# A change to a kernel

A Trainium2 kernel in raw Bass. Each change is traced through the code before it is run; then its result is given, and at the end why.

## The kernel

This version passes the check below. Parts that the changes do not touch are left out, as marked.

~~~python
import concourse.bass as bass
import concourse.mybir as mybir
F32 = mybir.dt.float32
F16 = mybir.dt.float16
I32 = mybir.dt.int32
U32 = mybir.dt.uint32
U8 = mybir.dt.uint8
ALU = mybir.AluOpType
ACT = mybir.ActivationFunctionType
AX = mybir.AxisListType
P = 128
NB, TOK, D = 8, 512, 512
NT = TOK // P
NC = D // P
CTX = 64
HEADS, HD = 16, 32
HPT = P // HD
HID = 2048
NH = HID // P
NE, NG, INTER, TOPK = 32, 8, 192, 8
GR = NG * INTER
NR = GR // P
Y_SCALE = 1024.0
W_TOP = 2.0 ** 14
A_TOP = 2.0 ** 15
P_SCALE = 2.0 ** 14
# ... lines 27 to 29 left out
class Signal:
    def __init__(self, sem):
        self.sem, self.n = sem, 0
class Queue:
# ... lines 34 to 41 left out
    def play(self, eng):
        seen = {}
        for waits, fn, sig, inc in self.steps:
            for s, v in waits:
                if seen.get(s, 0) < v:
                    eng.wait_ge(s.sem, v)
                    seen[s] = v
            ins = fn(eng)
            if sig is not None:
                ins.then_inc(sig.sem, inc)
# ... lines 52 to 57 left out
class Slot:
    def __init__(self, ap):
        self.ap, self.ready, self.free = ap, [], []
def build(nc, x_in, ctx_in, mask_in, gx_in, gf_in, wq, wg, bg, wkv, wo, w1, b1, w2, b2,
          gw, gup, dnp, mg, dom, xa, xb, out, stack):
    def sem(name):
        return Signal(stack.enter_context(nc.semaphore(name)))
    PE, ACTQ, DVE, POOL, SP = (Queue() for _ in range(5))
    KB = 256
    arena = stack.enter_context(nc.sbuf_tensor("arena", [P, 207 * KB], F32))
    def at(kb, words, dt=F32, parts=P):
        o = int(round(kb * KB))
        v = arena[0:parts, o:o + words]
        return v if dt == F32 else v.bitcast(dt)
    def pair(kb, k, n):
        w = k * n // 2
        r = "p (k n) -> p k n"
        return (at(kb, w, F16).rearrange(r, k=k),
                at(kb + w / KB, w, F16).rearrange(r, k=k))
    w1T = pair(0, NC, HID)
    w2T = pair(32, NH, D)
    wkvT = at(0, NC * 2 * D).rearrange("p (c n) -> p c n", c=NC)
    ctxT = at(16, NC * NB * CTX).rearrange("p (c n) -> p c n", c=NC)
    phik = at(24, D)
    expk = at(26, D)
    vaug = [at(28 + 3 * i, NC * 132).rearrange("p (j n) -> p j n", j=NC) for i in range(2)]
    ctxn = at(36, 4 * D).rearrange("p (t n) -> p t n", t=4)
    silu_s = [Slot(at(2 * i, TOK)) for i in range(3)]
    prod_s = [Slot(at(6 + 2 * i, TOK)) for i in range(3)]
    mact_s = [Slot(at(12 + 2 * i, TOK)) for i in range(3)]
# ... lines 88 to 94 stand in the diff
    dnT = pair(112, NR, D)
    xv = [at(k, NT * D).rearrange("p (t n) -> p t n", t=NT) for k in (136, 144, 128)]
    x_slots = [Slot(v) for v in xv]
    yT_slots = [Slot(pair(152, NC, TOK)), Slot(pair(160, NC, TOK))]
    yn_s = [Slot(at(168 + 2 * i, D)) for i in range(2)]
    h_s = [Slot(at(172 + 2 * i, TOK)) for i in range(2)]
    hh_s = [Slot(pair(176 + 2 * i, 1, TOK)) for i in range(3)]
    stg = [Slot(at(182 + 2 * i, D)) for i in range(4)]
    top = [190.0]
    def small(words, dt=F32):
        o = top[0]
        top[0] += (words + 7) // 8 * 8 / KB
        assert top[0] <= 207
# ... lines 108 to 117 stand in the diff
    junk = chi
    craw = at(182, D)
    cT = [at(184 + i / 2, NC * CTX // 2, F16).rearrange("p (c s) -> p c s", c=NC) for i in range(2)]
    sco = at(185, NT * CTX).rearrange("p (t s) -> p t s", t=NT)
    pcat = at(186, NT * P // 2, F16).rearrange("p (t s) -> p t s", t=NT)
    pT = at(187, TOK // 2, F16)
    wTs = [at(188 + i, TOK // 2, F16) for i in range(2)]
    prob = at(185, NT * NE).rearrange("p (t s) -> p t s", t=NT)
    prep = at(185.5, NT * NE).rearrange("p (t s) -> p t s", t=NT)
    wcat = small(NT * P // 2, F16).rearrange("p (t s) -> p t s", t=NT)
    onehot = small(GR // 2, F16)
    invg = small(NE)
    diag = small(NE)
    bgT, b1T = small(NC), small(NH)
    invq, invgt, inv1, invga, invup, invgw = (small(n) for n in (NC, NC, NH, NR, NR, 1))
# ... lines 133 to 135 left out
    wsq = small(64)
    wbnd = small(64)
    gains = small(4)
    tanhg = small(4)
    stats = small(NT * 6).rearrange("p (t s) -> p t s", t=NT)
    mv = small(NT * 2).rearrange("p (t s) -> p t s", t=NT)
    vs, rs, nhalf = small(NT), small(NT), small(NT)
# ... lines 143 to 148 left out
    sc = {k: small(1) for k in
          ("mo", "m2", "md", "mc", "mv", "b1", "bg", "bu", "so", "s2", "sd", "sc", "to", "t1", "td",
           "kd", "c_o", "c_2", "c_d", "u0", "u1", "u2")}
    mgi = small(1, I32)
    mgf = small(1)
    domt = small(NG, I32)
    bank = [Slot(stack.enter_context(nc.psum_tensor(f"bank{i}", [P, 512], F32))) for i in range(8)]
    ring = {"banks": list(range(8)), "at": 0}
    def next_bank():
        b = bank[ring["banks"][ring["at"] % len(ring["banks"])]]
        ring["at"] += 1
        return b
    def block4(b):
        return b.ap[:, :].rearrange("p (c n) -> p c n", c=NC)
    s_const, s_constp = sem("s_const"), sem("s_constp")
    s_in = sem("s_in")
    s_xl = [sem(f"s_xl{i}") for i in range(3)]
# ... lines 166 to 172 stand in the diff
    p = {k: sem("pe_" + k) for k in ("ln", "w", "proj", "kv", "nd", "at", "out", "h", "soft", "route", "cx")}
    def pe_tr(outap, inap, idn, sig=None, after=()):
        return PE(lambda e: e.transpose(outap, inap, idn), sig, after)
    def pe_mm(outap, l, r, start, stop, sig=None, after=()):
        return PE(lambda e: e.matmul(outap, l, r, start=start, stop=stop), sig, after)
    def v_ts(o, i, s1, s2, op0, op1, sig, after=(), q=None):
        if s2 is None:
            return (q or DVE)(lambda e: e.tensor_scalar(o, i, s1, None, op0), sig, after)
        return (q or DVE)(lambda e: e.tensor_scalar(o, i, s1, s2, op0, op1), sig, after)
    def v_tt(o, i, j, op, sig, after=(), q=None):
        return (q or DVE)(lambda e: e.tensor_tensor(o, i, j, op), sig, after)
    def v_stt(o, i, s, j, op0, op1, sig, after=()):
        return DVE(lambda e: e.scalar_tensor_tensor(out=o, in0=i, scalar=s, in1=j, op0=op0, op1=op1), sig, after)
    def v_red(o, i, op, sig, after=(), absolute=False):
        return DVE(lambda e: e.tensor_reduce(o, i, AX.X, op, apply_absolute_value=absolute), sig, after)
    def v_rec(o, i, sig, after=()):
        return DVE(lambda e: e.reciprocal(o, i), sig, after)
    def v_cp(o, i, sig, after=()):
        return DVE(lambda e: e.tensor_copy(o, i), sig, after)
    def act(o, i, f, sig, after=(), bias=None, scale=1.0, accum=None):
        kw = {}
        if bias is not None:
            kw["bias"] = bias
        if accum is not None:
            kw["accum_out"] = accum
        return ACTQ(lambda e: e.activation(o, i, f, scale=scale, **kw), sig, after)
    def load(o, i, sig, after=(), slow=False):
        return SP(lambda e: e.dma_start(o, i, allow_slow_non_contiguous=slow), sig, after, 16)
# ... lines 201 to 220 left out
    def load_x(slot, src, b, after=()):
        i = x_slots.index(slot)
        v = src[b].rearrange("(t p) n -> p t n", p=P)
        slot.ready = load(slot.ap[:, :, :], v, s_xl[i], [slot.free, after])
        slot.free = []
    def store_x(slot, dst, b):
        i = x_slots.index(slot)
        v = dst[b].rearrange("(t p) n -> p t n", p=P)
        e = SP(lambda e: e.dma_start(v, slot.ap[:, :, :]), s_xs[i], [slot.ready], 16)
        slot.free = [e]
        return e
    def ln_stats(x):
        ev = []
        for t in range(NT):
            e = DVE(lambda e, t=t: e.bn_stats(stats[:, t, :], x.ap[:, t, :]), d["ln"], [x.ready])
# ... lines 236 to 245 stand in the diff
                       p["ln"] if c == NC - 1 else None, [e, b.free, e_id])
        yn.free = [e2]
        cols = slice(t * P, (t + 1) * P)
        hi, lo = yT.ap[0][:, :, cols], yT.ap[1][:, :, cols]
# ... lines 250 to 275 stand in the diff
        b = next_bank()
        for c in range(NC):
            e = pe_tr(block4(b)[:, c, :], slot.ap[:, c * P:(c + 1) * P], ident,
                      p["w"] if c == NC - 1 else None, [slot.ready, b.free, e_id])
        slot.free = [e]
        return b, e
    def stage_load(i, segs, zero=False):
        slot = stg[i % 4]
        ev = slot.free
        if zero:
            ev = [POOL(lambda e: e.memset(slot.ap, 0.0), g["w"], [slot.free])]
        for dst, src in segs(slot.ap):
            slot.ready = load(dst, src, s_stg[i % 4], ev)
        slot.free = []
    def row_groups(nt, segs, dst, inv, squares=None, zero=False, done=None):
# ... lines 291 to 293 left out
        for t in range(nt):
            k = slice(c0 + t, c0 + t + 1)
            def pre(i, t=t, k=k):
                slot = stg[i % 4]
                e = v_red(wmax[:, k], slot.ap, ALU.max, d["w"], [slot.ready], absolute=True)
                e = v_ts(wpow[:, k].bitcast(U32), wmax[:, k].bitcast(U32), EXP_BITS, None,
                         ALU.bitwise_and, None, d["w"], [e])
                e = v_ts(wpow[:, k], wpow[:, k], TINY, None, ALU.max, None, d["w"], [e])
                e = v_rec(wrec[:, k], wpow[:, k], d["w"], [e])
                v_ts(inv[:, t:t + 1], wpow[:, k], 1.0 / (W_TOP * Y_SCALE), None, ALU.mult, None, d["w"])
                e = v_ts(slot.ap, slot.ap, wrec[:, k], W_TOP, ALU.mult, ALU.mult, g["w"], [e], q=POOL)
# ... lines 305 to 311 stand in the diff
                slot.free = [e] + slot.sq
                e = split_group(b, *dst(t), e, None)
                if t == nt - 1 and done is not None:
                    done(e, slot.sq)
            groups.append([lambda i, t=t: stage_load(i, lambda s: segs(t, s), zero), pre, post])
        return c0
    def max_groups(n, segs, name, more=None):
# ... lines 319 to 321 left out
        for t in range(n):
            def pre(i, t=t):
                slot = stg[i % 4]
                e = v_red(wmax[:, c0 + t:c0 + t + 1], slot.ap, ALU.max, d["w"], [slot.ready], absolute=True)
                slot.free = [e]
# ... lines 327 to 332 left out
            groups.append([lambda i, t=t: stage_load(i, lambda s: segs(t, s)), pre, lambda i: None])
    def all_max(ap, after):
        return POOL(lambda e: e.partition_all_reduce(ap, ap, P, bass.bass_isa.ReduceOp.max), g["s"], [after])
    def pow2_scale(o, m, after):
        e = v_ts(sc["u0"].bitcast(U32), m.bitcast(U32), EXP_BITS, None, ALU.bitwise_and, None, d["s"], after)
        e = v_ts(sc["u0"], sc["u0"], TINY, None, ALU.max, None, d["s"], [e])
        e = v_rec(sc["u1"], sc["u0"], d["s"], [e])
        return v_ts(o, sc["u1"], W_TOP, None, ALU.mult, None, d["s"], [e])
    def col_groups(n, segs, dst, scale, done=None):
        for t in range(n):
            def post(i, t=t):
                slot = stg[i % 4]
                b, e = turn_group(slot)
                e = split_group(b, *dst(t), e, scale)
                if t == n - 1 and done is not None:
# ... lines 348 to 364 stand in the diff
                    groups[pipe["load"]][0](pipe["load"])
                    pipe["load"] += 1
    def weights_until(n):
        while pipe["post"] < n:
            weights(1)
    def rows_of(w):
        return lambda t, s: [(s, w[t * P:(t + 1) * P, :])]
    def to_cols(wT):
        return lambda t: (wT[0][:, :, t * P:(t + 1) * P], wT[1][:, :, t * P:(t + 1) * P])
    def squares_bound(names, c0, n, inv, bias=None):
        k = slice(c0, c0 + n)
        def done(e, sq):
            e = v_ts(wbnd[:, k], inv[:, 0:n], Y_SCALE, None, ALU.mult, None, d["s"], [e, sq, s_last("w")])
            e = v_tt(wbnd[:, k], wbnd[:, k], wbnd[:, k], ALU.mult, d["s"], [e])
            e = v_tt(wbnd[:, k], wbnd[:, k], wsq[:, k], ALU.mult, d["s"], [e])
            e = v_ts(wbnd[:, k], wbnd[:, k], NORM2, TINY, ALU.mult, ALU.max, d["s"], [e])
            if bias is not None:
                e2 = v_tt(wsq[:, k], bias, bias, ALU.mult, d["s"], [e, e_small])
# ... lines 383 to 392 left out
    x_slots[0].ready = []
    load_x(x_slots[0], x_in, 0)
    row_groups(NC, rows_of(wq), to_cols(wqT), invq)
    row_groups(NC, rows_of(wg), to_cols(wgT), invgt)
    n_qg = len(groups)
    weights(1)
    bcast = lambda v: v.partition_broadcast(P)
# ... lines 400 to 406 stand in the diff
    load(mgi[NE:2 * NE, :], mg.rearrange("(e o) -> e o", o=1), s_in)
    e_small = load(domt[0:1, :], dom.rearrange("(o g) -> o g", o=1), s_in)
    e_ctx = load(ctxn, ctx_in.rearrange("b s n -> (b s) n").rearrange("(t p) n -> p t n", p=P), s_ctx)
# ... lines 410 to 416 stand in the diff
        e_oh = v_ts(onehot[0:2 * NE, gg * INTER:(gg + 1) * INTER], ones[0:2 * NE, :], mgf[0:2 * NE, :], float(gg),
                    ALU.mult, ALU.is_equal, d["c"], [e_mgf, e_cst])
    def project(wT, tiles, yT, sig, step=None):
        b = next_bank()
        n = 0
        for h, l in ((0, 0), (0, 1), (1, 0)):
            for c in range(NC):
                e = pe_mm(b.ap[:, :], wT[l][:, c, tiles * P:(tiles + 1) * P], yT.ap[h][:, c, :],
                          n == 0, n == 3 * NC - 1, sig if n == 3 * NC - 1 else None,
                          [yT.ready, b.free, w_ready[id(wT)]] if n == 0 else ())
                n += 1
        b.ready = [e]
        return b, e
    w_ready = {}
    def weights_done(wT):
        w_ready[id(wT)] = [(d["w"], d["w"].n), (a["w"], a["w"].n)]
    kv_ready = {}
    def make_kv():
# ... lines 435 to 455 left out
        for t in range(4):
# ... lines 457 to 477 left out
            for half in range(2):
                for jj in range(0, NC, 2):
# ... lines 480 to 485 left out
                    e2 = v_tt(kvs[:, 2 * t + half, jj:jj + 2, :], b.ap[:, 0:264].rearrange("p (j n) -> p j n", j=2),
# ... lines 487 to 496 left out
    s_kvl = [sem(f"s_kvl{i}") for i in range(2)]
    phi_free, tg_free = [], []
    phi_ready, tg_ready = {}, {}
    def q_tile(b, j):
        bk, e = project(wqT, j, yT_slots[0], p["proj"])
        hm, hr = h_s[0], h_s[1]
        e1 = v_ts(hm.ap, bk.ap[:, :], 0.0, None, ALU.min, None, d["q"], [e, hm.free])
        e2 = act(hr.ap, bk.ap[:, :], ACT.Relu, a["q"], [e1, hr.free], scale=invq[:, j:j + 1])
        e3 = act(phi[:, j, :], hm.ap, ACT.Exp, a["q"], [e1, phi_free], scale=invq[:, j:j + 1])
        bk.free = [e1, e2]
        hm.free = [e3]
        e4 = v_tt(phi[:, j, :], phi[:, j, :], hr.ap, ALU.add, g["q"], [e3, e2], q=POOL)
        hr.free = [e4]
        phi_ready[j] = e4
    def gate_tile(b, j):
        bk, e = project(wgT, j, yT_slots[0], p["proj"])
        yT_slots[0].free = [e]
        e1 = act(tg[:, j, :], bk.ap[:, :], ACT.Tanh, a["g"], [e, tg_free, e_bg, e_ih],
                 bias=bgT[:, j:j + 1], scale=invgt[:, j:j + 1])
        bk.free = [e1]
        tg_ready[j] = e1
    att = {}
    def numden(b, t):
        bb = [next_bank(), next_bank()]
        for j in range(NC):
            e = pe_mm(bb[j // 2].ap[:, (j % 2) * 132:(j % 2) * 132 + 132], phi[:, j, t * P:(t + 1) * P],
# ... lines 523 to 529 stand in the diff
        e1 = v_rec(zr16, zd16, d["att"], [e1])
        for i in range(2):
            o = s.ap[:, i * 256:(i + 1) * 256].rearrange("p (j h e) -> p j h e", j=2, h=HPT)
            n = v[i][:, :, 0:P].rearrange("p j (h e) -> p j h e", h=HPT)
            z = zr16[:, 8 * i:8 * i + 8].rearrange("p (j h) -> p j h", j=2).unsqueeze(3).to_broadcast([P, 2, HPT, HD])
            e2 = v_tt(o, n, z, ALU.mult, d["att"], [e1, s.free])
            bb[i].free = [e2]
        s.ready = [e2]
        s.free = []
    zd16, zr16 = small(16), small(16)
    def zd_v(i):
# ... lines 541 to 547 stand in the diff
                      p["at"] if j == NC - 1 else None, [s.ready, bk.free])
        s.free = [e]
        cols = slice(t * P, (t + 1) * P)
        w = yn_s[t % 2]
        wv = w.ap.rearrange("p (j n) -> p j n", j=NC)
        e1 = v_stt(wv, tg[:, :, cols], 1.0, block4(bk), ALU.add, ALU.mult, d["att"],
                   [e, w.free, [tg_ready[j] for j in range(NC)]])
        bk.free = [e1]
        tg_free[:] = [e1]
        e2 = act(aT.ap[0][:, :, cols], wv, ACT.Copy, a["att"], [e1, aT.free, kv_ready["to"]], scale=sc["to"])
        e3 = v_stt(aT.ap[1][:, :, cols], wv, sc["to"], aT.ap[0][:, :, cols], ALU.mult, ALU.subtract, d["att"],
                   [e2, aT.free])
        w.free = [e3]
        if t == 0:
            aT.ready = []
        aT.ready.append(e3)
    def project_out(b, t, x):
        bk = next_bank()
        n = 0
        cols = slice(t * P, (t + 1) * P)
        for h, l in ((0, 0), (0, 1), (1, 0)):
            for c in range(NC):
                e = pe_mm(bk.ap[:, :], aT.ap[h][:, c, cols], woT[l][:, c, :], n == 0, n == 3 * NC - 1,
                          p["out"] if n == 3 * NC - 1 else None,
                          [aT.ready, bk.free, w_ready[id(woT)]] if n == 0 else ())
                n += 1
        e1 = v_stt(x.ap[:, t, :], bk.ap[:, :], sc["c_o"], x.ap[:, t, :], ALU.mult, ALU.add, d["res"], [e, ev_co])
        bk.free = [e1]
# ... lines 576 to 599 stand in the diff
        e = v_tt(sc["u2"], sc["to"], sc["so"], ALU.mult, d["s"], [e, kv_ready["to"]])
        e = v_rec(sc["u2"], sc["u2"], d["s"], [e])
        e = v_ts(sc["c_o"], sc["u2"], tanhg[:, 0:1], 0.5, ALU.mult, ALU.mult, d["s"], [e, e_tg])
        ev_co.append(e)
    max_groups(NC, rows_of(wo), "o", scale_out)
    col_groups(NC, rows_of(wo), lambda t: (woT[0][:, :, t * P:(t + 1) * P], woT[1][:, :, t * P:(t + 1) * P]), "o")
    weights_until(len(groups))
    weights_done(woT)
    c1 = row_groups(NH, rows_of(w1), to_cols(w1T), inv1, squares=True)
    groups[-1][2] = (lambda old, f: lambda i: (old(i), f((d["w"], d["w"].n), stg[i % 4].sq)))(
        groups[-1][2], squares_bound("b1", c1, NH, inv1, b1T))
    col[0] = 0
    seg2 = lambda t, s: [(s, w2[(t // 4) * P:(t // 4 + 1) * P, (t % 4) * D:(t % 4 + 1) * D])]
    dst2 = lambda t: tuple(w2T[h][:, 4 * (t % 4):4 * (t % 4) + 4, (t // 4) * P:(t // 4 + 1) * P] for h in range(2))
    n_a = len(groups)
    def scale_2(e):
        e = pow_half(sc["u2"], sc["b1"], [ev_bound["b1"], e])
        e = v_ts(sc["t1"].bitcast(U32), sc["u2"].bitcast(U32), EXP_BITS, None, ALU.bitwise_and, None, d["s"], [e])
        e = v_ts(sc["t1"], sc["t1"], A_TOP, None, ALU.mult, None, d["s"], [e])
        e = v_tt(sc["u2"], sc["t1"], sc["s2"], ALU.mult, d["s"], [e])
        e = v_rec(sc["u2"], sc["u2"], d["s"], [e])
        e = v_ts(sc["c_2"], sc["u2"], tanhg[:, 2:3], None, ALU.mult, None, d["s"], [e, e_tg])
        ev_2.append(e)
    ev_2 = []
    col[0] = 40
    max_groups(16, seg2, "2", scale_2)
# ... lines 626 to 660 stand in the diff
    regs = {}
    def dyn_load(dst, src_fn, gg, sig, after):
        def go(e):
            if gg not in regs:
                regs[gg] = e.value_load(domt[0:1, gg:gg + 1], min_val=0, max_val=NE - 1)
            return e.dma_start(dst, src_fn(regs[gg]))
        return SP(go, sig, after, 16)
    def expert_rows(off):
        def segs(t, s):
            found, r = [], t * P
            while r < (t + 1) * P:
                gg, i0 = divmod(r, INTER)
# ... lines 673 to 689 left out
    def stage_load_dyn(i, segs):
        slot = stg[i % 4]
        for dst, gg, src in segs(slot.ap):
            slot.ready = dyn_load(dst, src, gg, s_stg[i % 4], [slot.free, e_small])
        slot.free = []
# ... lines 695 to 709 left out
    def scale_d(e):
# ... lines 711 to 715 left out
        e1 = v_ts(sc["kd"], sc["td"], 1.0 / P_SCALE, None, ALU.mult, None, d["s"], [e])
# ... lines 717 to 720 left out
    k0 = len(groups)
    max_groups(NR, expert_cols, "d", scale_d)
    dynamic(k0, expert_cols)
    k0 = len(groups)
    dstd = lambda t: tuple(dnT[h][:, 4 * (t % 3):4 * (t % 3) + 4, (t // 3) * P:(t // 3 + 1) * P] for h in range(2))
    col_groups(NR, expert_cols, dstd, "d")
    dynamic(k0, expert_cols)
    def gw_done(e, sq):
        e = v_ts(diag, ident[:, 0:NE], invgw, None, ALU.mult, None, d["s"], [s_last("w"), e])
        b = next_bank()
        e = pe_mm(b.ap[:, 0:NE], onesP, diag, True, True, p["route"], [e, b.free, e_ones])
        e = v_cp(invg, b.ap[:, 0:NE], d["s"], [e])
        b.free = [e]
# ... lines 734 to 745 stand in the diff
                e = pe_mm(acc[t].ap[:, :], hv[h][:, 0, t * P:(t + 1) * P], wT[l][:, j, :],
                          j == 0 and i == 0, j == n - 1 and i == 2,
                          p["out"] if (i == 2 and (t == NT - 1 or j == n - 1)) else None,
                          [act_slot.ready, start_after(t)] if i == 0 else ())
            if j == n - 1:
                acc[t].ready = [e]
        act_slot.free = [e]
    def up_gelu(b, j, yT):
        bk, e = project(w1T, j, yT, p["h"])
        hs, hh = h_s[j % 2], hh_s[(b * NH + j) % 3]
        e1 = act(hs.ap, bk.ap[:, :], ACT.Gelu, a["h"], [e, hs.free], bias=b1T[:, j:j + 1], scale=inv1[:, j:j + 1])
        bk.free = [e1]
        e2 = v_ts(hh.ap[0][:, 0, :], hs.ap, sc["t1"], None, ALU.mult, None, d["h"], [e1, hh.free, ev_2])
# ... lines 759 to 773 stand in the diff
        for t in range(NT):
            e = v_stt(x.ap[:, t, :], acc[t].ap[:, :], factor, x.ap[:, t, :], ALU.mult, ALU.add, d["res"],
# ... lines 776 to 827 stand in the diff
                for c in range(NC):
                    e = pe_tr(v16[:, h, c, :], src[:, c * P:(c + 1) * P], ident16, p["cx"] if (h, c) == (1, NC - 1) else None,
                              [e1, e2, e_i16, bk.free])
            for h in range(2):
                e3 = v_cp(cT[h][:, :, :], v16[:, h, :, 0:CTX], d["cx"], [e, free["cT"]])
            bk.free = [e3]
            st["cT"] = e3
        def scores():
            bk = next_bank()
            v = bk.ap[:, 0:NT * CTX].rearrange("p (t s) -> p t s", t=NT)
            for t in range(NT):
# ... lines 839 to 848 left out
            e1 = v_ts(mneg, m, 1e30, -1e30, ALU.mult, ALU.add, d["soft"], [e_mf, s_last("soft")])
            e2 = v_ts(st_c, sc["sc"], Y_SCALE * float(D) ** 0.5, None, ALU.mult, None, d["soft"], [kv_ready["sc"]])
            e2 = v_rec(st_c, st_c, d["soft"], [e2])
# ... lines 852 to 863 left out
        def turn_p():
# ... lines 865 to 872 left out
        def readout():
# ... lines 874 to 876 left out
            for t in range(NT):
# ... lines 878 to 880 left out
                e1 = v_stt(x.ap[:, t, :], bk.ap[:, :], st_r, x.ap[:, t, :], ALU.mult, ALU.add, d["res"], [e, e0, x.ready])
# ... lines 882 to 884 left out
        def router():
# ... lines 886 to 894 left out
            R = d["route"]
# ... lines 896 to 904 left out
            for t in range(NT):
                e1 = DVE(lambda q, t=t: q.max(top8[:, t, :], prob[:, t, :]), R, [e])
                e2 = DVE(lambda q, t=t: q.match_replace(prep[:, t, :], top8[:, t, :], prob[:, t, :], -1.0), R, [e1])
            e = v_stt(prob[:, :, :], prep[:, :, :], -1.0, prob[:, :, :], ALU.is_equal, ALU.mult, R, [e2])
            e = v_red(r4[5], prob[:, :, :], ALU.add, R, [e])
            e = v_rec(r4[5], r4[5], R, [e])
            e = v_ts(r4[5], r4[5], P_SCALE, None, ALU.mult, None, R, [e])
            e = v_tt(prob[:, :, :], prob[:, :, :], bc(r4[5]), ALU.mult, R, [e])
            e = v_cp(wcat[:, :, 0:NE], prob[:, :, :], R, [e, free["wcat"], e_ms])
            st["w"] = v_tt(wcat[:, :, NE:2 * NE], prob[:, :, :], wcat[:, :, 0:NE], ALU.subtract, R, [e])
        def turn_w():
            bk = next_bank()
            v16 = bk.ap[:, :].bitcast(F16)
            for t in range(NT):
                e = pe_tr(v16[:, t * P:(t + 1) * P], wcat[:, t, :], ident16, p["route"] if t == NT - 1 else None,
                          [st["w"], bk.free])
            free["wcat"] = [e]
# ... lines 922 to 939 stand in the diff
        e1 = act(s.ap, bg_.ap[:, :], ACT.Silu, a["h"], [e, s.free], scale=invga[:, j:j + 1])
        bg_.free = [e1]
        bu_, e = project(upT, j, yT, p["h"])
        m = prod_s[n % 3]
# ... lines 944 to 949 stand in the diff
        wT_free[b % 2] = [e]
        r, rh = mact_s[n % 3], macth_s[n % 3]
        e3 = v_stt(r.ap, bw.ap[:, :], sc["kd"], m.ap, ALU.mult, ALU.mult, d["h"], [e, e2, r.free, ev_d])
        bw.free = [e3]
        m.free = [e3]
        e4 = act(rh.ap[0][:, 0, :], r.ap, ACT.Copy, a["h"], [e3, rh.free])
        e5 = v_tt(rh.ap[1][:, 0, :], r.ap, rh.ap[0][:, 0, :], ALU.subtract, g["x"], [e4, rh.free], q=POOL)
        r.free = [e5]
        rh.ready = [e5]
    e_out = []
    side = []
    total = NB * NR
# ... lines 962 to 983 stand in the diff
        def _(eng):
            SP.play(eng)
        @block.gpsimd
        def _(eng):
            POOL.play(eng)
        @block.scalar
        def _(eng):
            ACTQ.play(eng)
        @block.vector
        def _(eng):
            DVE.play(eng)
        @block.tensor
        def _(eng):
# ... lines 997 to 1001 left out
def kernel(**inputs):
# ... lines 1003 to 1014 left out
    xa = nc.dram_tensor("x_after_attention", (NB, TOK, D), F32, kind="Internal").ap()
    xb = nc.dram_tensor("x_after_ffn", (NB, TOK, D), F32, kind="Internal").ap()
# ... lines 1017 to 1021 left out
~~~

## The check

Each version is built for the chip and then run in the instruction-level simulator with its race detector on. The run must end, and the outputs must be finite and agree with the reference within bounds. A version can fail by a data race, a semaphore race, a deadlock, NaN or inf, wrong values, a read of memory that it has not written, or a refusal by the build. The simulator fills memory that was never written with NaN and refuses most reads of bytes that still belong to an earlier tile. The race detector takes semaphore waits and drains, with what follows from them, as order. Queue order serves between TensorE's matmuls and transposes, except in the row-tile case below; on another engine it does not order a compute instruction's write after an earlier compute instruction's read, whatever the distance. It also counts as data races, when nothing orders them, two engines on one PSUM bank and 32-partition quadrant, reads included; two matmuls from different row tiles of one tiling mode into one bank and quadrant; and two Pool instructions in which different Q7 cores both read or both write the same 16 partitions, the cores being counted from each operand's start partition. A wait on an engine's compute instruction covers its earlier compute instructions. Most reads of SBUF or PSUM bytes last written under another tensor's name are refused, padding included.

## Change 1, to the kernel above

~~~diff
--- before.py
+++ after.py
@@ -88,7 +88,6 @@
     macth_s = [Slot(pair(18 + 2 * i, 1, TOK)) for i in range(3)]
     wqT, wgT, woT = pair(64, NC, D), pair(72, NC, D), pair(80, NC, D)
     kvs = at(88, NB * NC * 132).rearrange("p (b j n) -> p b j n", b=NB, j=NC)
-    att_s = [Slot(at(105 + 2 * i, D)) for i in range(3)]
     gateT, upT = pair(64, NC, GR), pair(88, NC, GR)
     phi = at(112, NC * TOK).rearrange("p (c n) -> p c n", c=NC)
     tg = at(120, NC * TOK).rearrange("p (c n) -> p c n", c=NC)
@@ -108,10 +107,11 @@
         return at(o, words, dt)
     ident = small(P)
     ident16 = small(P // 2, F16)
+    att_s = [Slot(at(106 + 2 * i, D)) for i in range(3)] + [Slot(small(D))]
     bmask = at(62, 132)
     ones = at(61, INTER)
     masku = at(60.25, NB * CTX // 4, U8)
-    gb2 = small(D)
+    gb2 = att_s[3].ap
     maskf = small(NB * CTX)
     chi = small(D // 2, F16)
     clo = small(D // 2, F16)
@@ -166,7 +166,7 @@
     s_xs = [sem(f"s_xs{i}") for i in range(3)]
     s_stg = [sem(f"s_stg{i}") for i in range(4)]
     s_ctx = sem("s_ctx")
-    s_craw = sem("s_craw")
+    s_craw, s_b2 = sem("s_craw"), sem("s_b2")
     d = {k: sem("dve_" + k) for k in ("c", "ln", "w", "q", "kv", "att", "h", "res", "soft", "route", "cx", "s")}
     a = {k: sem("act_" + k) for k in ("c", "ln", "w", "q", "g", "kv", "att", "h", "soft", "route", "cx")}
     g = {k: sem("pool_" + k) for k in ("ln", "w", "q", "s", "x")}
@@ -236,10 +236,13 @@
             ev.append(DVE(lambda e, t=t: e.bn_aggr(mv[:, t, :], stats[:, t, :]), d["ln"], [e]))
         e = v_ts(vs, mv[:, :, 1], 1e-5, Y_SCALE ** -2, ALU.add, ALU.mult, d["ln"], ev)
         return [e, POOL(lambda e: e.tensor_tensor(rs, vs, nhalf, ALU.pow), g["ln"], [e])]
-    def ln_tile(x, yT, t, est, first, last):
+    def ln_norm(x, t, est):
         yn = yn_s[t % 2]
-        e = v_ts(yn.ap, x.ap[:, t, :], mv[:, t, 0:1], rs[:, t:t + 1], ALU.subtract, ALU.mult,
-                 d["ln"], [est, yn.free])
+        yn.ready = v_ts(yn.ap, x.ap[:, t, :], mv[:, t, 0:1], rs[:, t:t + 1], ALU.subtract, ALU.mult,
+                        d["ln"], [est, yn.free])
+    def ln_turn(yT, t):
+        yn = yn_s[t % 2]
+        e = yn.ready
         b = next_bank()
         for c in range(NC):
             e2 = pe_tr(block4(b)[:, c, :], yn.ap[:, c * P:(c + 1) * P], ident,
@@ -250,26 +253,30 @@
         e3 = act(hi, block4(b), ACT.Copy, a["ln"], [e2, yT.free])
         e4 = v_tt(lo, block4(b), hi, ALU.subtract, d["ln"], [e3, yT.free])
         b.free = [e3, e4]
-        if first:
+        if t == 0:
             yT.ready = []
         yT.ready.append(e4)
     def ln_tasks(x, yT):
         st = {}
         def stage0():
-            st["e"] = ln_stats(x())
-        def tile(t):
-            ln_tile(x(), yT, t, st["e"], t == 0, t == NT - 1)
-        return [stage0] + [lambda t=t: tile(t) for t in range(NT)]
+            st["e"] = ln_stats(x)
+        def step(t):
+            if t > 0:
+                ln_turn(yT, t - 1)
+            if t < NT:
+                ln_norm(x, t, st["e"])
+        return [stage0] + [lambda t=t: step(t) for t in range(NT + 1)]
     groups = []
     col = [0]
     def split_group(b, hi, lo, e, scale):
+        src = block4(b)[:, :, 0:hi.shape[2]]
         if scale is not None:
             e, scale = [e, ev_scale[scale]], sc["s" + scale]
-        e3 = act(hi, block4(b), ACT.Copy, a["w"], [e], scale=1.0 if scale is None else scale)
+        e3 = act(hi, src, ACT.Copy, a["w"], [e], scale=1.0 if scale is None else scale)
         if scale is None:
-            e4 = v_tt(lo, block4(b), hi, ALU.subtract, d["w"], [e3])
+            e4 = v_tt(lo, src, hi, ALU.subtract, d["w"], [e3])
         else:
-            e4 = v_stt(lo, block4(b), scale, hi, ALU.mult, ALU.subtract, d["w"], [e3])
+            e4 = v_stt(lo, src, scale, hi, ALU.mult, ALU.subtract, d["w"], [e3])
         b.free = [e3, e4]
         return e4
     def turn_group(slot):
@@ -305,7 +312,7 @@
                 slot.ready = [e]
                 slot.sq = []
                 if squares is not None:
-                    slot.sq = [act(junk, slot.ap, ACT.Square, a["w"], [e], accum=wsq[:, k])]
+                    slot.sq = [act(junk, slot.ap, ACT.Square, a["w"], [e, (a["w"], a["w"].n)], accum=wsq[:, k])]
             def post(i, t=t):
                 slot = stg[i % 4]
                 b, e = turn_group(slot)
@@ -348,17 +355,17 @@
                     done(e)
             groups.append([lambda i, t=t: stage_load(i, lambda s: segs(t, s)), lambda i: None, post])
     pipe = {"load": 0, "pre": 0, "post": 0}
-    def weights(n):
+    def weights(n=1):
         for _ in range(n):
             if pipe["post"] >= len(groups):
                 return
-            while pipe["load"] < min(len(groups), pipe["post"] + 4):
-                groups[pipe["load"]][0](pipe["load"])
-                pipe["load"] += 1
             if pipe["pre"] < len(groups):
+                while pipe["load"] < min(len(groups), pipe["post"] + 4):
+                    groups[pipe["load"]][0](pipe["load"])
+                    pipe["load"] += 1
                 groups[pipe["pre"]][1](pipe["pre"])
                 pipe["pre"] += 1
-            if pipe["pre"] - pipe["post"] >= 2 or pipe["pre"] == len(groups):
+            if pipe["pre"] - pipe["post"] >= 3 or pipe["pre"] == len(groups):
                 groups[pipe["post"]][2](pipe["post"])
                 pipe["post"] += 1
                 if pipe["load"] < min(len(groups), pipe["post"] + 4):
@@ -400,7 +407,6 @@
     load(gains[:, 0:2], bcast(gx_in), s_in)
     load(gains[:, 2:4], bcast(gf_in), s_in)
     load(masku.bitcast(I32), bcast(mask_in.rearrange("b s -> (b s)")), s_in)
-    load(gb2, bcast(b2), s_in)
     load(bgT, bg.rearrange("(j p) -> p j", p=P), s_in, slow=True)
     load(b1T, b1.rearrange("(j p) -> p j", p=P), s_in, slow=True)
     load(mgi[0:NE, :], mg.rearrange("(e o) -> e o", o=1), s_in)
@@ -410,7 +416,6 @@
     e_tg = act(tanhg, gains, ACT.Tanh, a["c"], [e_small])
     e_mf = v_cp(maskf, masku, d["c"], [e_small])
     e_bg = v_ts(bgT, bgT, 0.5, None, ALU.mult, None, d["c"], [e_small])
-    e_gb = v_ts(gb2, gb2, tanhg[:, 2:3], None, ALU.mult, None, d["c"], [e_tg])
     e_va = v_red(msum, maskf.rearrange("p (b s) -> p b s", b=NB), ALU.max, d["c"], [e_mf])
     e_mgf = v_cp(mgf[0:2 * NE, :], mgi[0:2 * NE, :], d["c"], [e_small])
     for gg in range(NG):
@@ -523,7 +528,7 @@
                       kvs[:, b, j, :], True, True, p["nd"] if j % 2 else None,
                       [phi_ready[j], bb[j // 2].free, kv_ready["kvs"]])
         phi_free[:] = [e]
-        s = att_s[t % 3]
+        s = att_s[t]
         v = [x.ap[:, 0:264].rearrange("p (j n) -> p j n", j=2) for x in bb]
         for i in range(2):
             e1 = v_ts(zd_v(i), v[i][:, :, P:P + HPT], 1e-6, None, ALU.add, None, d["att"], [e, s_last("att")])
@@ -541,7 +546,7 @@
         return zd16[:, 8 * i:8 * i + 8].rearrange("p (j h) -> p j h", j=2)
     aT = yT_slots[1]
     def gate_att(b, t):
-        s = att_s[t % 3]
+        s = att_s[t]
         bk = next_bank()
         for j in range(NC):
             e = pe_tr(block4(bk)[:, j, :], s.ap[:, j * P:(j + 1) * P], ident,
@@ -576,24 +581,19 @@
         x.ready = [e1]
         return e
     xs = [x_slots[b % 3] for b in range(NB)]
-    e_xl = {}
-    for f in ln_tasks(lambda: xs[0], yT_slots[0]):
-        weights(1)
+    for f in ln_tasks(xs[0], yT_slots[0]):
+        weights()
         f()
     weights_until(NC)
     weights_done(wqT)
     load_x(xs[1], x_in, 1)
     for j in range(NC):
         q_tile(0, j)
-        weights(1)
+        weights()
     weights_until(2 * NC)
     weights_done(wgT)
     e_ih = v_ts(invgt, invgt, 0.5, None, ALU.mult, None, d["s"], [s_last("w")])
-    for j in range(NC):
-        gate_tile(0, j)
     load_x(xs[2], x_in, 2)
-    for f in ln_tasks(lambda: xs[1], yT_slots[0]):
-        f()
     make_kv()
     ev_co = []
     def scale_out(e):
@@ -626,35 +626,50 @@
     col_groups(16, seg2, dst2, "2")
     n_b = len(groups)
     e_sa = {}
-    per_iter = (n_b - pipe["post"] + 6) // 7
-    for b in range(1, NB + 1):
-        x = xs[b - 1]
-        todo = [0]
-        def some():
-            weights(max(0, (per_iter * (todo[0] + 1)) // 8 - (per_iter * todo[0]) // 8))
-            todo[0] += 1
-        for t in range(NT):
-            numden(b - 1, t)
-            if t == 2:
-                gate_att(b - 1, 0)
-        for t in range(1, NT):
-            gate_att(b - 1, t)
+    xf = [x_slots[i] for i in (2, 0, 1, 0, 1, 0, 1, 0)]
+    owed = [0.0]
+    rate = (n_b - pipe["post"] + 2) / (7 * 15.0)
+    def some():
+        owed[0] += rate
+        while owed[0] >= 1:
+            weights()
+            owed[0] -= 1
+    for b in range(NB + 1):
+        for j in range(NC):
+            if 0 < b < NB:
+                q_tile(b, j)
+            if b > 0:
+                gate_att(b - 1, j)
+                some()
+        if b == NB - 1:
+            load_x(xf[0], xa, 0, [e_sa[0]])
         if b < NB:
             for j in range(NC):
-                q_tile(b, j)
+                gate_tile(b, j)
+                numden(b, j)
+                if b > 0:
+                    some()
+        norms = []
+        if b + 1 < NB:
+            norms = ln_tasks(xs[b + 1], yT_slots[0])
+        elif b == NB - 1:
+            norms = ln_tasks(xf[0], yT_slots[0])
+        for t in range(NT + 2):
+            if norms:
+                norms.pop(0)()
+            if b > 0 and t < NT:
+                e = project_out(b - 1, t, xs[b - 1])
+            if b > 0:
                 some()
-            for j in range(NC):
-                gate_tile(b, j)
-                some()
-            if b + 1 < NB:
-                for f in ln_tasks(lambda: xs[b + 1], yT_slots[0]):
-                    f()
-        for t in range(NT):
-            e = project_out(b - 1, t, x)
-        aT.free = [e]
-        e_sa[b - 1] = store_x(x, xa, b - 1)
-        if b + 2 < NB:
-            load_x(xs[b + 2], x_in, b + 2)
+        if b > 0:
+            aT.free = [e]
+            e_sa[b - 1] = store_x(xs[b - 1], xa, b - 1)
+            if b + 2 < NB:
+                load_x(xs[b + 2], x_in, b + 2)
+            if b == NB - 1:
+                load_x(xf[1], xa, 1, [e_sa[1]])
+    e_gb = load(gb2, bcast(b2), s_b2, [att_s[3].free])
+    e_gb = v_ts(gb2, gb2, tanhg[:, 2:3], None, ALU.mult, None, d["c"], [e_gb, e_tg])
     weights_until(n_b)
     weights_done(w1T)
     weights_done(w2T)
@@ -734,12 +749,12 @@
         ev_gw.append(e)
     ev_gw = []
     row_groups(1, lambda t, s: [(s[0:NE, :], gw)], lambda t: (gwgroup[0], gwgroup[1]), invgw, zero=True, done=gw_done)
-    gwgroup = [small(NC * P // 2, F16).rearrange("p (c s) -> p c s", c=NC) for _ in range(2)]
+    gwgroup = [small(NC * NE // 2, F16).rearrange("p (c s) -> p c s", c=NC) for _ in range(2)]
     n_d = len(groups)
     ring["banks"], ring["at"] = [4, 5, 6, 7], 0
     acc = bank[0:4]
     PASSES = ((0, 0), (0, 1), (1, 0))
-    def down(j, n, act_slot, wT, start_after, last):
+    def down(j, n, act_slot, wT, start_after):
         hv = act_slot.ap
         for t in range(NT):
             for i, (h, l) in enumerate(PASSES):
@@ -759,15 +774,10 @@
         e3 = v_stt(hh.ap[1][:, 0, :], hs.ap, sc["t1"], hh.ap[0][:, 0, :], ALU.mult, ALU.subtract, d["h"], [e2])
         hs.free = [e3]
         hh.ready = [e3]
-    xs = [x_slots[b % 2] for b in range(NB)]
-    load_x(xs[0], xa, 0, [e_sa[0]])
-    load_x(xs[1], xa, 1, [e_sa[1]])
-    for f in ln_tasks(lambda: xs[0], yT_slots[0]):
-        f()
     def add_bias(x):
         for t in range(NT):
             x.ready = [v_tt(x.ap[:, t, :], x.ap[:, t, :], gb2, ALU.add, g["x"], [x.ready, (d["ln"], d["ln"].n), e_gb], q=POOL)]
-    add_bias(xs[0])
+    add_bias(xf[0])
     e_sb = {}
     down_free = [list(acc[t].free) for t in range(NT)]
     def residual(x, factor, ev):
@@ -776,52 +786,23 @@
                       [acc[t].ready, ev, x.ready])
             down_free[t] = [e]
         x.ready = [e]
-    total = NB * NH
-    per_step = (n_d - pipe["post"]) / (total - 8)
-    owed = 0.0
-    side = []
-    for J in range(total + 2):
-        if J < total:
-            b, j = divmod(J, NH)
-            up_gelu(b, j, yT_slots[b % 2])
-            if j == NH - 1:
-                yT_slots[b % 2].free = [(p["h"], p["h"].n)]
-            if j == 3 and b + 1 < NB:
-                side += ln_tasks(lambda b=b: xs[b + 1], yT_slots[(b + 1) % 2]) + [lambda b=b: add_bias(xs[b + 1])]
-            elif side:
-                side.pop(0)()
-            else:
-                owed += per_step * 16 / 9
-                while owed >= 1:
-                    weights(1)
-                    owed -= 1
-        if J >= 2:
-            b, j = divmod(J - 2, NH)
-            down(j, NH, hh_s[(J - 2) % 3], w2T, lambda t: down_free[t], None)
-            if j == NH - 1:
-                residual(xs[b], sc["c_2"], ev_2)
-                e_sb[b] = store_x(xs[b], xb, b)
-                if b + 2 < NB:
-                    load_x(xs[b + 2], xa, b + 2, [e_sa[b + 2]])
-    weights_until(n_d)
-    weights_done(gateT)
-    weights_done(upT)
-    weights_done(dnT)
-    xs = [x_slots[b % 2] for b in range(NB)]
-    s_soft = {}
+    xs = [x_slots[(b + 1) % 2] for b in range(NB)]
     def attention_tasks(b):
         x, yT = xs[b], yT_slots[b % 2]
-        L = ln_tasks(lambda: x, yT)
-        M = ln_tasks(lambda: x, yT)
+        L, M = ln_tasks(x, yT), ln_tasks(x, yT)
         st = {}
+        def load_context():
+            load(craw[0:CTX, :], ctx_in[b], s_craw, [free["craw"]])
+            st["craw"] = load(craw[CTX:P, :], ctx_in[b], s_craw, [free["craw"]])
         def context():
-            load(craw[0:CTX, :], ctx_in[b], s_craw, [free["craw"]])
-            e = load(craw[CTX:P, :], ctx_in[b], s_craw, [free["craw"]])
+            e = st["craw"]
             e1 = act(chi, craw, ACT.Copy, a["cx"], [e, kv_ready["sc"], free["chi"]], scale=sc["sc"])
             e2 = v_stt(clo[0:CTX, :], craw[0:CTX, :], sc["sc"][0:CTX, :], chi[0:CTX, :], ALU.mult, ALU.subtract,
                        d["cx"], [e1, free["chi"], e_ms])
             free["craw"] = [e1, e2]
             st["c"] = [e1, e2]
+        def turn_context():
+            e1, e2 = st["c"]
             bk = next_bank()
             v16 = bk.ap[:, :].bitcast(F16).rearrange("p (h c n) -> p h c n", h=2, c=NC)
             for h, src in enumerate((chi, clo)):
@@ -922,18 +903,59 @@
             wT_ready[b] = v_cp(wTs[b % 2], v16[:, 0:TOK], d["route"], [e, wT_free[b % 2]])
             bk.free = [wT_ready[b]]
         both = lambda *fs: (lambda: [f() for f in fs])
-        return [both(context, L[0]), both(L[1], L[2]), both(L[3], L[4]), scores, turn_p, readout,
-                M[0], both(M[1], M[2]), both(M[3], M[4]), router, turn_w]
+        rest = lambda: None
+        return [both(load_context, L[0]), both(context, L[1]), both(turn_context, L[2]), L[3], L[4], L[5],
+                scores, rest, turn_p, readout, M[0], M[1], M[2], M[3], M[4], M[5], router, rest, rest, turn_w]
     st_c, st_r = small(1), small(1)
-    late = [[s.free for s in stg], (d["w"], d["w"].n), (a["w"], a["w"].n)]
-    free = {k: late for k in ("craw", "cT", "chi", "pT", "pcat", "sco")}
-    free["wcat"] = []
-    wT_ready, wT_free = {}, [late, late]
-    load_x(xs[0], xb, 0, [e_sb[0]])
+    free, wT_ready, wT_free = {"wcat": []}, {}, [[], []]
+    def second_phase():
+        late = [[s.free for s in stg], (d["w"], d["w"].n), (a["w"], a["w"].n)]
+        for k in ("craw", "cT", "chi", "pT", "pcat", "sco"):
+            free[k] = late
+        wT_free[:] = [late, late]
+    total = NB * NH
+    rate = (n_d - pipe["post"] + 2) / ((NB - 1) * 2.0 * NH - 7 * (NB - 1) - 8)
+    owed = [0.0]
+    side = []
+    def beside():
+        if side:
+            side.pop(0)()
+        else:
+            some()
+    for J in range(total + 2):
+        if J < total:
+            b, j = divmod(J, NH)
+            up_gelu(b, j, yT_slots[b % 2])
+            if j == NH - 1:
+                yT_slots[b % 2].free = [(p["h"], p["h"].n)]
+            beside()
+        if J >= 2:
+            bd, jd = divmod(J - 2, NH)
+            down(jd, NH, hh_s[(J - 2) % 3], w2T, lambda t: down_free[t])
+            if jd == NH - 1:
+                residual(xf[bd], sc["c_2"], ev_2)
+                e_sb[bd] = store_x(xf[bd], xb, bd)
+                if 0 < bd < NB - 2:
+                    load_x(xf[bd + 2], xa, bd + 2, [e_sa[bd + 2]])
+                elif bd == NB - 2:
+                    load_x(xs[0], xb, 0, [e_sb[0]])
+            elif J < total:
+                if jd == 1 and bd + 1 < NB:
+                    if bd == 0:
+                        load_x(xf[2], xa, 2, [e_sa[2]])
+                    side += ln_tasks(xf[bd + 1], yT_slots[(bd + 1) % 2]) + [lambda x=xf[bd + 1]: add_bias(x)]
+                elif jd == 1:
+                    weights_until(n_d)
+                    weights_done(gateT)
+                    weights_done(upT)
+                    weights_done(dnT)
+                    second_phase()
+                    side += attention_tasks(0)
+            beside()
+    while side:
+        side.pop(0)()
     load_x(xs[1], xb, 1, [e_sb[1]])
-    for f in attention_tasks(0):
-        f()
-    def expert_tile(b, j, yT):
+    def expert_tile(b, j, yT, beside):
         n = b * NR + j
         bg_, e = project(gateT, j, yT, p["h"])
         s = silu_s[n % 3]
@@ -944,6 +966,7 @@
         e2 = v_stt(m.ap, bu_.ap[:, :], invup[:, j:j + 1], s.ap, ALU.mult, ALU.mult, d["h"], [e, e1, m.free])
         bu_.free = [e2]
         s.free = [e2]
+        beside()
         bw = next_bank()
         e = pe_mm(bw.ap[:, :], onehot[:, j * P:(j + 1) * P], wTs[b % 2], True, True, p["h"],
                   [wT_ready[b], bw.free, e_oh])
@@ -962,22 +985,21 @@
     for J in range(total + 1):
         if J < total:
             b, j = divmod(J, NR)
-            expert_tile(b, j, yT_slots[b % 2])
+            if j == 0 and b + 1 < NB:
+                side = attention_tasks(b + 1)
+            expert_tile(b, j, yT_slots[b % 2], lambda: side and side.pop(0)())
             if j == NR - 1:
                 yT_slots[b % 2].free = [(p["h"], p["h"].n)]
         if J >= 1:
             bd, jd = divmod(J - 1, NR)
-            down(jd, NR, macth_s[(J - 1) % 3], dnT, lambda t: down_free[t], None)
+            down(jd, NR, macth_s[(J - 1) % 3], dnT, lambda t: down_free[t])
             if jd == NR - 1:
                 residual(xs[bd], sc["c_d"], ev_d)
                 e_out.append(store_x(xs[bd], out, bd))
                 if bd + 2 < NB:
                     load_x(xs[bd + 2], xb, bd + 2, [e_sb[bd + 2]])
-        if J < total:
-            if j == 0 and b + 1 < NB:
-                side = attention_tasks(b + 1)
-            if side:
-                side.pop(0)()
+        if side:
+            side.pop(0)()
     SP(lambda e: e.nop(), None, [(s, s.n) for s in s_xs])
     with nc.Block() as block:
         @block.sync
~~~

### Trace

1. Diff inventory.
- att_s moves from three slots at 105 KiB to three at 106 plus a fourth from small(D). gb2 becomes that fourth slot.
- New semaphore s_b2.
- ln_tile splits into ln_norm and ln_turn (yn_s, mv, rs, yT).
- split_group reads a sliced bank. The squares activation gains an a["w"] wait.
- weights lets pre run 3 ahead of post.
- The b2 load and its scaling move after the attention loop.
- numden and gate_att index att_s[t]. gate_tile(0) and ln for b=1 move into the loop.
- The attention loop is rebuilt. xf = slots (2,0,1,0,1,0,1,0) for the FFN.
- gwgroup shrinks.
- down loses an argument.
- The second phase uses xs[b] = x_slots[(b+1)%2]. Attention tasks are split into 20, and attention_tasks(0) starts inside the FFN.
- expert_tile calls beside.

2. Space. kvs is 8*4*132 = 4224 words, 16.5 KiB, so 88..104.5. att_s[0..2] takes 106..112, and phi starts at 112. The fourth slot costs the same small(D) as the old gb2. gwgroup falls from 512 to 128 words in total, so the small area shrinks. No overlap and no growth.

3. gb2 sharing. The last reader of att_s[3] as an attention slot is the transpose in gate_att(7,3), which sets `s.free = [e]`. The load waits on `[att_s[3].free]`, the scaling waits on the load and e_tg, and add_bias waits on e_gb. s_b2 has one increment of 16. Closed by `load(gb2, bcast(b2), s_b2, [att_s[3].free])`.

4. att_s rotation. numden(b,j) writes slot j, and gate_att(b-1,j) was queued in the same trip before it. The write waits on s.free. Trip 0 starts with an empty free list. Slot 3 at b=8 is read by gate_att(7,3) only. Order holds.

5. phi and tg. At b=1, q_tile(1,0) writes phi after phi_free, the last matmul of numden(0,3), which reads every j. gate_att(0..3) all come before gate_tile(1,0), which waits on tg_free, the last DVE read; that wait covers the earlier ones. Fine.

6. LN split. step(1) runs turn(0) then norm(1). step(2) runs turn(1), then norm(2) into yn_s[0], waiting on yn.free from turn(0). step(4) runs turn(3) only. The old e is kept as yn.ready. gate_att also uses yn_s as w, but only before the norms of its trip, when the previous LN has ended: six tasks fit the `NT + 2` trips. yT.free is read when each turn is built, after the gate tiles. For rs, the Pool pow waits on the new vs, a DVE instruction behind the earlier norms. Closed.

7. weights. On entry pre-post is at most 2 and loads reach post+4, so group pre is loaded. pre(i) touches slot i%4, and the reload of that slot comes only after post(i-4). At pre == len everything is already loaded. Four slots suffice.

8. split_group slice. For ordinary groups hi.shape[2] is 128, the full block. For gwgroup it is 32 rows, the NE real ones. The zeroed staging fills the rest. Legal shapes.

9. x slots in attention. xs[5] is slot 2, stored to xa in trip 6. Trip 7 loads xa[0] into slot 2, waiting on slot.free and e_sa[0]. Slot 0 (xs[6]) is stored in trip 7, then load_x(xf[1]) waits on that. xf[2] is slot 1, loaded at bd=0, jd=1, after the store of xs[7]. xf[3] is slot 0, loaded at bd=1 after the store of xf[1]. These waits hold.

10. What else lives under slot 2? `xv` places slot 2 at 128..136 KiB. `dnT = pair(112, NR, D)`: 12*512/2 = 3072 words = 12 KiB per half, so hi is 112..124 and lo is 124..136. Lo rows k=4..11 are 128..136, exactly slot 2. Formerly the FFN used slots 0 and 1 only. Its last slot-2 access was the store of xs[5], and the xa[5] load waited on that store at bd=3, about J=65. The dnT writes came near J=93.

11. Does anything now order those writes after xf[0]'s store? e_sb[0] is queued at J=17: `SP(... dma_start(v, slot.ap...), s_xs[i], ...)`. Slot 2 was stored twice before (xs[2], xs[5]), so this store brings s_xs[2] to 48. It reads 128..136.

12. Timing of the dnT writes. The second batch is gate 12, up 12, maxima 12, dnT columns 12 and gw 1, about 49 groups if the unseen gate/up calls are NR each. rate = 51/(224-49-8) = 51/167 = 0.305 per some(). Post of group 36 needs about 39 weights calls, hence about 128 some() calls. Each block of 16 steps gives roughly 24 such calls, so the first dnT column group falls near J=86..90, and t=1 and t=2 follow closely.

13. Waits on s_xs[2] >= 48. x_slots[2].free holds it, but slot 2 is never loaded again: xf[1..7] and the new xs use slots 0 and 1. The only explicit use before the tail nop is `load_x(xs[0], xb, 0, [e_sb[0]])` at bd == 6, jd == 15, J=113. The wait for e_sa[5] asks only for 32. That leaves J=86..113 without the wait.

14. Could order arrive indirectly? The lo write is `v_stt(lo, src, scale, hi, ..., d["w"], [e3])`, after e3 (ACT) and e (PE transposes). Those wait on the staging load, b.free, e_id and ev_scale. stage_load_dyn waits on `[slot.free, e_small]`. None carries s_xs[2]=48. The store's wait on `slot.ready` orders the DVE residual before the store, the opposite direction. A later SP load finishing does not prove the store finished: the Trainium skill's DMA page says completion is not FIFO per issuing engine. The unseen lines at 695 to 709 cannot alter the printed col_groups post, though a wait inside the unseen scale_d cannot be excluded; e_sb[0] is a later name, unlikely there.

15. Would values suffer? The store has dozens of steps to finish, so the data is likely intact. Still, a DMA read of 128..136 and a DVE write to it have no semaphore between them.

16. Second phase. xs[0] is slot 1, loaded after xf[6]'s store. attention_tasks(0) begins after weights_until(n_d) and second_phase, whose late lists cover staging and the a["w"]/d["w"] work. It writes yT_slots[0], free since block 6, while block 7 reads yT_slots[1]. xs[1] is slot 0, loaded after xf[7]'s store. Twenty side tasks fit 24 calls per block. No fault here.

17. Weighing. The att_s, gb2, LN, staging and second-phase changes close. The remaining fault is xf[0] in slot 2: its store to xb reads bytes that dnT's low half overwrites before any wait on that store. It does not depend on values or schedule, and no deadlock or build refusal is seen ahead of it. The forecast is a data race; the unseen wait lists are the main doubt.

Verdict before the run: it fails with a data race (chance of passing: 24 in 100).

### Result

The version failed with a data race.

~~~text
RaceCondition: Single-core race (core 0)
READ(arena) without proper synchronization with prior op WRITE(arena) which is DVE instruction #1526, but this READ is only synchronized with DVE instructions through #1525.
Prior Instruction I-6514 : DVE TensorScalarPtr wait:S[pe_out]>=196 out=[dt.float32@arena_set+36864:[[52992, 128], [1, 512]]] in=[dt.float32@bank0_set:[[512, 128], [1, 512]], dt.float32@arena_set+52376:[[52992, 128], [1, 1]], dt.float32@arena_set+36864:[[52992, 128], [1, 512]]] op0=AluOpType.mult reverse0=False op1=AluOpType.add reverse1=False apply_transpose=False is_tensor_scalar_addr=False is_scalar_tensor_tensor=True is_tensor_tensor_scan=False negate_second_output=False  update:S[dve_res]++1
Current Instruction I-6526 : DVE TensorScalarPtr wait:S[pe_ln]>=79 out=[dt.float32@arena_set+43008:[[52992, 128], [1, 512]]] in=[dt.float32@arena_set+36864:[[52992, 128], [1, 512]], dt.float32@arena_set+51912:[[52992, 128], [1, 1]], dt.float32@arena_set+51928:[[52992, 128], [1, 1]]] op0=AluOpType.subtract reverse0=False op1=AluOpType.mult reverse1=False apply_transpose=False is_tensor_scalar_addr=False is_scalar_tensor_tensor=False is_tensor_tensor_scan=False negate_second_output=False  update:S[dve_ln]++1
~~~

## Trying a fix

Word 36864 is 144 KiB, `x_slots[1]`, tile 0. `pe_out>=196` is 32 + 8*19 + 12, so DVE #1526 is `residual(xs[0], ...)` of expert block 0. The reader writes `yn_s[0]` after `pe_ln>=79`, the third turn of block 1's second norm: it is block 2's first `ln_norm`, on `xs[2]`, the same slot. At J=12 change 1 sets `side = attention_tasks(b + 1)` ahead of `expert_tile`, whose `beside()` runs block 2's `ln_stats` before `residual`, `store_x` and `load_x(xs[2], ...)` are queued. The statistics take the old `x.ready`; `ln_norm` waits only on them. The tasks must start after that load is queued. Moving the assignment there supplies `x.ready` for every block; a wait inside `ln_norm` would leave the statistics on old data. The FFN loop starts its tasks after their loads.

~~~diff
--- before.py
+++ after.py
@@ -986,6 +986,4 @@
         if J < total:
             b, j = divmod(J, NR)
-            if j == 0 and b + 1 < NB:
-                side = attention_tasks(b + 1)
             expert_tile(b, j, yT_slots[b % 2], lambda: side and side.pop(0)())
             if j == NR - 1:
@@ -999,4 +997,6 @@
                 if bd + 2 < NB:
                     load_x(xs[bd + 2], xb, bd + 2, [e_sb[bd + 2]])
+        if J < total and j == 0 and b + 1 < NB:
+            side = attention_tasks(b + 1)
         if side:
             side.pop(0)()
~~~

Statistics of block b+1 now follow the load into its slot and wait on it, and the norm follows the statistics. A block offers 1 + 11*2 = 23 calls for 20 tasks, so `turn_w` runs at j=10, before the next block reads `wT_ready`. No space changes. A later race in left-out lines could still be hidden, but blocks 0 and 1 already went through the same tasks, so a pass is likely. Chance of passing: 88 in 100.

The patched version passed the check.

The clean run confirms that the first task of block 2 was popped too early; the patched version was not run on a chip. The patch cures the fault, since block 2's statistics now wait on their own load. It gives up the one pop inside `expert_tile` at j = 0, which leaves 23 calls a block for 20 tasks; the other pops between the two projections and the one-hot matmul stay. No other printed place needs the change.

## Why change 1 failed

A same-engine read on VectorE needs a wait that covers the write, or an explicit drain between them: the message asks for synchronization with the write, and the Trainium skill's VectorE page agrees that the automatic DRAIN after each op does not make a read-after-write safe. `ln_norm` waits on `[est, yn.free]`, never on `x.ready`, so it is as safe as the moment at which its statistics were built.

Before the change the tasks were created after the down block, with the residual, the store and the new load already queued. A chip is harmed too: by the code, the statistics come from block 0's data, and the norm does not wait for block 2's load.

The trace in hindsight. The right outcome was reached by a wrong cause. Step 14 decided it: "A later SP load finishing does not prove the store finished". That does not hold for the store's read, which alone matters here: within one ring a later packet's write comes after an earlier packet's read. Later staging loads on SP likely give that order; their expert shapes are left out. The patched version has the same slot 2 and dnT lines and ran clean.

Step 12's 49 groups and 51/167 = 0.305 per call hold if the left-out gate and up calls have `NR` groups each, but its calls per block and its first J do not. A block of the FFN loop makes 32 calls, of which 7 go to side tasks, so 25 are left and not 24, and the 128th `some()` falls at J=82, not at J=86..90. The column group t=1, the first that writes bytes of slot 2, falls at J=87, so the span in step 13 barely moves.

Step 2's "No overlap" leaves out `upT`, whose 88..112 KiB share the bytes of `att_s[0..2]`. That does no harm: the writes to `upT` wait on transposes that stand behind the last attention reads in the TensorE queue.

Step 16's "No fault here" is false: it counts calls, but does not run the trip at J = 12. Step 17 is therefore false where it says that the second-phase changes close, and the fault in slot 2 that it calls the remaining one was reported by neither run.

To carry over. When side tasks are created or popped earlier in a software-pipelined loop, run the trip where a buffer changes owner and check that the first task that reads the buffer is popped after the previous owner's last write and the new load have been queued. `x.ready` is read when the task queues its instructions; creating the list of tasks earlier does no harm by itself.
